# A change to a kernel

A Trainium2 kernel in raw Bass. Each change is traced through the code before it is run; then its result is given, and at the end why.

## The kernel

This version passes the check below. Parts that the changes do not touch are left out, as marked.

~~~python
from contextlib import ExitStack
import concourse.bass as bass
import numpy as np
from concourse import mybir
F32, R32, BF16 = mybir.dt.float32, mybir.dt.float32r, mybir.dt.bfloat16
ALU = mybir.AluOpType
ACT = mybir.ActivationFunctionType
AX = mybir.AxisListType
P = 128
IMAGES, SIDE, D = 8, 16, 256
SEQ = SIDE * SIDE
TOKENS = IMAGES * SEQ
TILES = TOKENS // P
KD = D // P
HEADS, DH = 16, 16
BLOCK = 512
# ... lines 17 to 21 left out
ROW = D + 4
TOP, PACK4 = 4, 2 * P
PAIRS = [(0, 0), (1, 0), (2, 0), (0, 1), (1, 1), (0, 2)]
STACK = len(PAIRS) * DH
SHIFT = 2
RING = 3
class Phase:
    def __init__(self, nc, name):
        self.nc, self.name, self.ctx, self.sems = nc, name, ExitStack(), []
    def sem(self, name):
        s = self.ctx.enter_context(self.nc.semaphore(f"{self.name}_{name}"))
        self.sems.append(s)
        return s
    def sbuf(self, name, shape, dt=F32):
        return self.ctx.enter_context(self.nc.sbuf_tensor(f"{self.name}_{name}", shape, dt))
# ... lines 37 to 48 left out
        self.eng, self.sem, self.n = eng, sem, 0
# ... lines 50 to 56 left out
        last = eng.matmul(out, lhs(a, k), rhs(b, k), start=i == 0, stop=i == len(terms) - 1)
# ... lines 58 to 60 left out
        last = eng.matmul(out, lhs(k), rhs(k), start=k == 0, stop=k == n_k - 1)
# ... lines 62 to 68 left out
def normalise(nc, G, name, norm, loads=(), splits=(), rests=True, stats_there=False, eps=1e-5):
    X, U, RT, ident, ps = G["X"], G["U"], G["RT"], G["ident"], G["psum"]
# ... lines 71 to 178 left out
        self.kind, self.phase = kind, Phase(nc, name)
        sb, sem = self.phase.sbuf, self.phase.sem
# ... lines 181 to 195 left out
def project(nc, G, name, jobs, scr_v=None, stacks=None):
    RT, QF, KF, ps = G["RT"], G["QF"], G["KF"], G["psum"]
    with Phase(nc, name) as ph:
# ... lines 199 to 224 left out
        with nc.Block() as block:
            @block.sync
            def _(sp):
                for n in range(STEPS):
                    _, _, vt, scr_q, scr_k, block = part_of(n)
                    tokens = slice(block * BLOCK, (block + 1) * BLOCK)
# ... lines 231 to 252 left out
            def _(pe):
                for n in range(STEPS):
                    W = part_of(n)[0]["raw"]
# ... lines 256 to 274 left out
            def _(act):
                for n in range(STEPS):
                    W = part_of(n)[0]
# ... lines 278 to 329 left out
def attend(nc, G, name, kind, vt, scr_q, scr_k, wo, bo=None, stacks=None, scr_v=None, scr_r=None, by_columns=False, stats=False):
    X, U, ident, ps, masks = G["X"], G["U"], G["ident"], G["psum"], G["mask"]
    softmax, rel, rows = kind != "linear", kind == "rel", kind == "rows"
    K = STACK + SHIFT if softmax else STACK
    PR = 8
    UNITS = 16
# ... lines 336 to 339 left out
    with Phase(nc, name) as ph:
        QS = ph.sbuf("q_stack", [P, RING, HEADS, SEQ], BF16) if rows else stacks.q
# ... lines 342 to 358 left out
        S = {n: ph.sem(n) for n in names}
# ... lines 360 to 382 left out
        with nc.Block() as block:
            @block.sync
            def _(sp):
# ... lines 386 to 402 left out
                def place_max(b, half):
# ... lines 404 to 406 left out
                    for part in range(2):
                        row = QS[STACK + part:STACK + part + 1, b % RING, half * 8:half * 8 + 8, :]
# ... lines 409 to 623 left out
            def _(dve):
# ... lines 625 to 635 left out
                def maxima(b, u):
                    dve.wait_ge(S["s_done"], index(b, UNITS, u + 1))
                    dve.tensor_reduce(MX[:, u // 8, :, u % 8], s_bank(u), AX.X, ALU.max).then_inc(S["s_used"], 1)
                def split_max(b, half, first=False):
# ... lines 640 to 643 left out
                    dve.tensor_scalar(MR[:, half, 0, :], bank, -1.0, None, ALU.mult).then_inc(S["neg_hi"], 1)
# ... lines 645 to 647 left out
                def mask(b, u):
                    dve.wait_ge(S["st_done"], index(b, TURNS, u // 2 + 1))
                    dve.tensor_tensor(PB[:, u % PR:u % PR + 2, :, 0:P], st_bank(u),
                                      masks[:].unsqueeze(1).to_broadcast([P, 2, 2, P]), ALU.mult).then_inc(S["probs"], 1)
                def normalise_context(b, t):
# ... lines 653 to 655 left out
                    if softmax:
                        dve.reciprocal(IV[:, t, :], src[:, :, DH]).then_inc(S["inv_ready"], 1)
                        dve.wait_ge(S["inv_ready"], index(b, 2, t + 1))
                        dve.tensor_tensor(dst, src[:, :, 0:DH], IV[:, t, :].unsqueeze(2).to_broadcast([P, HEADS, DH]),
                                          ALU.mult).then_inc(S["cn_ready"], 1)
                    else:
                        dve.tensor_copy(dst, src[:, :, 0:DH]).then_inc(S["cn_ready"], 1)
                def add_out(b):
                    dve.wait_ge(S["out_done"], b + 2)
                    dst = (U if rows else X)[:, bass.ds(2 * b, 2), :]
                    dve.tensor_tensor(dst, ps[:, 6, :].rearrange("p (t n) -> p t n", t=2), dst,
                                      ALU.add).then_inc(S["x_ready"], 1)
                    if stats:
                        dve.wait_ge(S["x_ready"], b + 2)
                        for t in range(2):
                            row = G["stats"][:, bass.ds(2 * b + t, 1), :].rearrange("p o n -> p (o n)")
                            src = (U if rows else X)[:, bass.ds(2 * b + t, 1), :].rearrange("p o n -> p (o n)")
                            dve.bn_stats(row, src).then_inc(S["stats"], 1)
# ... lines 674 to 748 left out
def attend_linear(nc, G, name, vt, scr_q, scr_k, wo, by_columns=False):
    X, ps, masks = G["X"], G["psum"], G["mask"]
    RING = 3
    PAIRS_OF = HEADS // 2
    HALF = HEADS // 2
    with Phase(nc, name) as ph:
        QS = ph.sbuf("q_stack", [P, RING, HEADS, SEQ], BF16)
# ... lines 756 to 763 left out
        S = {n: ph.sem(n) for n in names}
# ... lines 765 to 774 left out
        with nc.Block() as block:
# ... lines 776 to 786 left out
            def _(pe):
                def scores(b, p):
# ... lines 789 to 794 left out
                    for u in range(2):
                        for t in range(2):
                            tokens = slice(t * P, (t + 1) * P)
# ... lines 798 to 848 left out
            def _(dve):
                def add_out(b):
                    dve.wait_ge(S["out_done"], b + 1)
                    dst = X[:, 2 * b:2 * b + 2, :]
                    dve.tensor_tensor(dst, ps[:, 6, :].rearrange("p (t n) -> p t n", t=2), dst, ALU.add).then_inc(S["x_ready"], 1)
                for b in range(IMAGES):
                    for p in range(PAIRS_OF):
# ... lines 856 to 858 left out
                        dve.tensor_tensor(PB[:, 2 * p:2 * p + 2], st_bank(p),
                                          masks[:].unsqueeze(1).to_broadcast([P, 2, 2, P]), ALU.mult).then_inc(S["masked"], 1)
# ... lines 861 to 878 left out
def relative(nc, G, name, rel_h, rel_w, scr_r):
    QF, ps = G["QF"], G["psum"]
    with Phase(nc, name) as ph:
# ... lines 882 to 887 left out
        zeroed, done, ready = ph.sem("zeroed"), ph.sem("done"), ph.sem("ready")
# ... lines 889 to 891 left out
        UNITS = [(axis, t) for axis in range(2) for t in range(KD)]
        HALVES = 2 * len(UNITS)
# ... lines 894 to 903 left out
        with nc.Block() as block:
            @block.sync
            def _(sp):
                sp.wait_ge(zeroed, 2)
                for axis, table in enumerate((rel_h, rel_w)):
                    for j in range(8):
                        rows = slice(j * DH, (j + 1) * DH)
                        sp.dma_start(T[rows, axis, :, rows], table).then_inc(placed[axis], 16)
# ... lines 912 to 916 left out
                for s in spilled:
                    sp.wait_ge(s, 16 * HALVES // SLOTS)
            @block.tensor
            def _(pe):
                for u, (axis, t) in enumerate(UNITS):
                    pe.wait_ge(placed[axis], 16 * 8)
                    for g in range(4):
# ... lines 924 to 929 left out
                        last.then_inc(done, 1)
            @block.scalar
            def _(act):
                for u, (axis, t) in enumerate(UNITS):
                    if u >= 2:
                        act.wait_ge(rest1, 2 * (u - 1))
                    for g in range(4):
                        act.wait_ge(done, 4 * u + g + 1)
# ... lines 938 to 966 left out
def route(nc, G, name, wg, bias, n_exp, top, first_col, softmax, scr_g=None, packs=None, pack=PACK, halves=True):
    RT, GW, ident, ps = G["RT"], G["GW"], G["ident"], G["psum"]
    with Phase(nc, name) as ph:
# ... lines 970 to 979 left out
        loaded, done, ready, turned, chain, shifted, exped = (
            ph.sem(s) for s in ("loaded", "done", "ready", "turned", "chain", "shifted", "exped"))
# ... lines 982 to 984 left out
        masked, counted = ph.sem("masked"), ph.sem("counted")
# ... lines 986 to 996 left out
        GT = ph.sbuf("gates_t", [cols, TOKENS]) if scr_g is not None else None
        full = [P, TILES, n_exp, n_exp]
        with nc.Block() as block:
            @block.sync
            def _(sp):
# ... lines 1002 to 1004 left out
                if scr_g is not None:
                    sp.wait_ge(gates_ready, BLOCKS)
                    sp.dma_start(scr_g, GT[:]).then_inc(spilled, 16)
                    sp.wait_ge(spilled, 16)
            @block.tensor
            def _(pe):
                pe.wait_ge(loaded, 16 * (1 + (bias is not None)))
                for n in range(BLOCKS):
# ... lines 1013 to 1015 left out
                    last.then_inc(done, 1)
# ... lines 1017 to 1021 left out
                if packs:
# ... lines 1023 to 1028 left out
                    pe.matmul(ps[:, 6, 0:n], G["ones"][:], mask, start=True, stop=True).then_inc(counted, 1)
# ... lines 1030 to 1037 left out
            def _(act):
                for n in range(BLOCKS):
                    act.wait_ge(done, n + 1)
# ... lines 1041 to 1044 left out
                if scr_g is not None:
                    for n in range(BLOCKS):
                        act.wait_ge(gates_turned, n + 1)
                        act.activation(GT[:, n * BLOCK:(n + 1) * BLOCK], ps[0:cols, n, :], ACT.Copy).then_inc(gates_ready, 1)
            @block.vector
            def _(dve):
# ... lines 1051 to 1070 left out
                if packs:
                    link(dve.tensor_copy(MB[:], MK[:]))
                    dve.sem_inc(masked, 1)
                    dve.wait_ge(counted, 1)
# ... lines 1075 to 1114 left out
                    link(dve.tensor_reduce(G["gate_of_rank"][:, k, :], PK[:], AX.X, ALU.add))
# ... lines 1116 to 1119 left out
def shared(nc, G, name, w, n_exp, n_h, n_rest, rest, scr_g, scr_x, packs):
    X, U, RT, GW, ps = G["X"], G["U"], G["RT"], G["GW"], G["psum"]
# ... lines 1122 to 1129 left out
    UX = G["x_rows"]
# ... lines 1131 to 1134 left out
    def tiles(e):
# ... lines 1136 to 1140 left out
    with Phase(nc, name) as ph:
# ... lines 1142 to 1146 left out
        S = {n: ph.sem(n) for n in names}
        numbered, scattered = ph.sem("numbered"), ph.sem("scattered")
        ids = ph.sbuf("ids", [P, TILES], mybir.dt.int32)
# ... lines 1150 to 1155 left out
        with nc.Block() as block:
            @block.sync
            def _(sp):
                sp.dma_start(WR[:], w[n_exp]).then_inc(S["loaded"], 16)
                per_tile = P // rest
                for e in range(n_exp):
                    m, j = divmod(e, per_tile)
                    end = P if j == per_tile - 1 or e == n_exp - 1 else (j + 1) * rest
                    row = scr_g[e:e + 1, :].rearrange("o n -> (o n)").partition_broadcast(end - j * rest)
                    sp.dma_start(gates_of(m)[j * rest:end], row).then_inc(S["gates_loaded"], 16)
                sp.wait_ge(scattered, 16 * TOP * TILES)
            @block.tensor
            def _(pe):
# ... lines 1169 to 1175 left out
                def use_hidden(e, r, n, m):
                    s = slot(e, n, m)
                    pe.wait_ge(S["g_lo"], tile(e, n, m) + 1)
                    for t in range(TT):
                        if m == 0:
                            pe.wait_ge(S["added"], (e * BLOCKS + n) * TT + t + 1)
                        for i, (a, b) in enumerate(((0, 0), (0, 1), (1, 0))):
                            last = pe.matmul(ps[:, 4 + t, 0:D], GS[:, a, s, t * P:(t + 1) * P], down(r, b, m),
                                             start=m == 0 and i == 0, stop=m == tiles(e) - 1 and i == 2)
                        last.then_inc(S["used"], 1)
                def steps(e, r, n, before):
                    for m in range(tiles(e)):
# ... lines 1188 to 1190 left out
                        elif before:
                            use_hidden(*before, tiles(before[0]) - LAG + m)
# ... lines 1193 to 1201 left out
                for m in range(tiles(last_expert) - LAG, tiles(last_expert)):
                    use_hidden(last_expert, last_expert % 2, BLOCKS - 1, m)
            @block.scalar
            def _(act):
                def steps(e, r, n, splits):
                    for m in range(tiles(e)):
# ... lines 1208 to 1211 left out
                        if m == LAG - 1 and splits:
                            if not (isinstance(e, int) and e == 0):
                                act.wait_ge(S["used"], e * (BLOCKS * n_h * TT))
                            act.wait_ge(S["loaded"], e * 16 + 16)
                            q = slice(n * PART, (n + 1) * PART)
# ... lines 1217 to 1223 left out
            def _(dve):
                dve.sem_inc(S["hidden"], 2)
                dve.sem_inc(S["added"], TT)
                def add_out(e, n):
                    column = 0 if n_rest and is_last(e) else e
                    for t in range(TT):
                        dve.wait_ge(S["used"], (tile(e, n, tiles(e) - 1)) * TT + t + 1)
                        x, gate = X[:, n * TT + t, :], GW[:, n * TT + t, bass.ds(column, 1)]
                        dve.scalar_tensor_tensor(x, ps[:, 4 + t, 0:D], gate, x, ALU.mult, ALU.add).then_inc(S["added"], 1)
                def steps(e, n, before):
                    first = before is None
                    for m in range(tiles(e)):
                        c, s = tile(e, n, m), slot(e, n, m)
                        dve.wait_ge(S["silu"], c + 1)
                        if not first or m >= 2:
                            dve.wait_ge(S["g_lo"], c - 1)
                        if n_rest and is_last(e):
# ... lines 1241 to 1243 left out
                            dve.tensor_tensor(silu, silu, gates_of(m)[:, n * BLOCK:(n + 1) * BLOCK],
                                              ALU.mult).then_inc(S["gated"], 1)
                            dve.wait_ge(S["gated"], n * n_rest + m + 1)
                        dve.tensor_tensor(GF[:, s], ps[:, 2 * s + 1, :], SL[:, s], ALU.mult).then_inc(S["hidden"], 1)
                        if not first or m >= 2:
                            dve.wait_ge(S["used"], (c - 1) * TT)
# ... lines 1250 to 1254 left out
                    steps(e, 0, None if isinstance(e, int) and e == 0 else (e - 1, BLOCKS - 1))
                    for n in range(1, BLOCKS):
                        steps(e, n, (e, n - 1))
                expert(0, 0)
                expert(1, 1)
# ... lines 1260 to 1277 stand in the diff
                def steps(e, r, n, splits):
                    for m in range(tiles(e)):
                        s = slot(e, n, m)
                        pool.wait_ge(S["g_hi"], tile(e, n, m) + 1)
                        pool.tensor_tensor(GS[:, 1, s], GF[:, s], GS[:, 0, s], ALU.subtract).then_inc(S["g_lo"], 1)
                        if m == LAG - 1 and splits:
                            pool.wait_ge(S["w_hi"], e * PARTS + n + 1)
                            q = slice(n * PART, (n + 1) * PART)
                            pool.tensor_tensor(WS[:, 1 - r, 1, q], WR[:, q], WS[:, 1 - r, 0, q],
                                               ALU.subtract).then_inc(S["w_split"], 1)
                        scatter(2 * tile(e, n, m))
                        scatter(2 * tile(e, n, m) + 1)
# ... lines 1290 to 1292 left out
                expert(0, 0)
                expert(1, 1)
def streamed(nc, G, name, w, n_h, packs, scr_x, scr_y, out):
    X, ident, ps = G["X"], G["ident"], G["psum"]
    UP = 2 * KD * P
# ... lines 1298 to 1304 stand in the diff
        SU = ph.sbuf("up_split", [P, 2, 2, WU], R32)
        SD = ph.sbuf("down_split", [P, 2, 2, WD], R32)
        XT = ph.sbuf("x_pack", [P, RINGX, HALVES, ROW])
        XS = ph.sbuf("x_split", [P, 2, 2, KD, PACK4], R32)
        SL = ph.sbuf("silu", [P, 2, PACK4])
        hidden = ps[:, 3, 0:PACK4]
# ... lines 1311 to 1323 stand in the diff
            return SU[:, r, a, o:o + P]
        def down(r, a, m):
            return SD[:, r, a, m * D:(m + 1) * D]
        def tile_of(weights, m):
            return weights.rearrange("p (w m n) -> p w m n", w=2 * KD, m=n_h)[:, :, m, :]
# ... lines 1329 to 1332 left out
        with nc.Block() as block:
            @block.sync
            def _(sp):
                def load_weights(i):
                    r = i % 2
                    e = sp.value_load(G["pack_expert"][0:1, i:i + 1], min_val=0, max_val=w.shape[0] - 1)
                    row = w[bass.ds(e, 1)].rearrange("o p n -> (o p) n")
                    if i >= 2:
                        sp.wait_ge(S["up_lo"], (i - 1) * n_h)
                    sp.dma_start(RU[:, r], row[:, 0:WU]).then_inc(up_loaded[r], 16)
                    if i >= 2:
                        sp.wait_ge(S["down_lo"], (i - 1) * n_h)
                    sp.dma_start(RD[:, r], row[:, WU:WU + WD]).then_inc(down_loaded[r], 16)
# ... lines 1346 to 1352 stand in the diff
                load_weights(0)
# ... lines 1354 to 1381 stand in the diff
                    pe.wait_ge(x_loaded[i % RINGX], 16 * (i // RINGX + 1))
                    if i:
                        pe.wait_ge(S["x_lo"], i)
                    for j in range(HALVES):
                        for k in range(KD):
                            last = pe.transpose(turned()[:, k, j * P:(j + 1) * P],
                                                XT[:, i % RINGX, j, k * P:(k + 1) * P], ident[:])
# ... lines 1389 to 1400 left out
                def use_hidden(i, m):
                    c = i * n_h + m
                    pe.wait_ge(S["g_lo"], c + 1)
                    pe.wait_ge(S["down_lo"], c + 1)
                    if m == 0 and i >= 2:
                        pe.wait_ge(S["y_ready"], i - 1)
                    for t in range(HALVES):
# ... lines 1408 to 1410 left out
                    last.then_inc(S["used"], 1)
                turn_x(0)
                for i in range(packs):
                    for m in range(n_h):
# ... lines 1415 to 1418 left out
                        if c >= 0:
                            use_hidden(*divmod(c, n_h))
                for c in range(packs * n_h - LAG, packs * n_h):
                    use_hidden(*divmod(c, n_h))
            @block.scalar
            def _(act):
# ... lines 1425 to 1436 left out
                def high_down(i, m):
                    r, q = i % 2, slice(m * D, (m + 1) * D)
                    if m == 0:
                        act.wait_ge(down_loaded[r], 16 * (i // 2 + 1))
                    if i >= 2:
                        act.wait_ge(S["used"], (i - 2) * n_h + m + 1)
# ... lines 1443 to 1446 left out
                for i in range(packs):
                    for m in range(n_h):
# ... lines 1449 to 1457 left out
                        if c >= 2:
                            act.wait_ge(S["used"], c - 1)
# ... lines 1460 to 1463 left out
            def _(dve):
# ... lines 1465 to 1467 left out
                def low_down(i, m):
                    r, q = i % 2, slice(m * D, (m + 1) * D)
                    dve.wait_ge(S["down_hi"], i * n_h + m + 1)
                    dve.tensor_tensor(SD[:, r, 1, q], RD[:, r, q], SD[:, r, 0, q], ALU.subtract).then_inc(S["down_lo"], 1)
                def take_out(i):
# ... lines 1473 to 1480 stand in the diff
                        c = i * n_h + m
                        dve.wait_ge(S["silu"], c + 1)
                        if c:
                            dve.wait_ge(S["g_lo"], c)
                        dve.tensor_tensor(hidden, ps[:, c % 2, PACK4:2 * PACK4], SL[:, c % 2], ALU.mult).then_inc(S["hidden"], 1)
                        low_down(i, m)
                        if m == 2 and i + 1 < packs:
                            low_x(i + 1)
                        dve.wait_ge(S["g_hi"], c + 1)
                        dve.tensor_tensor(GS[:, 1, c % 2], hidden, GS[:, 0, c % 2], ALU.subtract).then_inc(S["g_lo"], 1)
# ... lines 1491 to 1504 stand in the diff
                    r = i % 2
                    pool.wait_ge(S["up_hi"], i * n_h + m + 1)
# ... lines 1507 to 1520 stand in the diff
                take_ids(1)
                for i in range(packs):
# ... lines 1523 to 1532 stand in the diff
    X, U, UX, W, ident, ps = G["X"], G["U"], G["x_rows"], G["w_all"], G["ident"], G["psum"]
    n_h = hidden // P
    UP = 2 * KD * hidden
    TURN, TAKE = 1, 2
    with Phase(nc, name) as ph:
        RINGX, AHEAD = 8, 5
        XT = ph.sbuf("x_pack", [P, RINGX, ROW])
# ... lines 1540 to 1543 left out
        Y = ph.sbuf("y_pack", [P, 3, D])
        ID = ph.sbuf("token_of_slot", [P, packs, 1], mybir.dt.uint32)
        scattered = [ph.sem(f"scattered{i}") for i in range(TILES)]
        x_loaded, y_stored = [ph.sem(f"x_loaded{r}") for r in range(RINGX)], [ph.sem(f"y_stored{r}") for r in range(3)]
        back = [ph.sem(f"back{i}") for i in range(4)]
        names = ["x_turned", "x_ready", "up_done", "silu", "hidden", "h_turned", "h_ready", "down_done", "y_ready", "id_ready",
                 "added", "stats"]
        S = {n: ph.sem(n) for n in names}
# ... lines 1552 to 1559 left out
        with nc.Block() as block:
            @block.sync
            def _(sp):
                def load_x(i):
                    if i >= RINGX:
                        sp.wait_ge(S["x_turned"], i - RINGX + 1)
                        sp.wait_ge(S["id_ready"], i - RINGX + 1)
                    sp.dma_start(XT[:, i % RINGX], scr_x[i * PACK:(i + 1) * PACK, :]).then_inc(x_loaded[i % RINGX], 16)
                for done in scattered:
                    sp.wait_ge(done, 16)
                for i in range(packs):
                    load_x(i)
                for r in range(3):
                    sp.wait_ge(y_stored[r], 16 * ((packs + 2 - r) // 3))
                for c in range(4):
                    tokens = slice(c * BLOCK, (c + 1) * BLOCK)
                    sp.dma_start(U[:, 4 * c:4 * c + 4, :], scr_y[tokens, :].rearrange("(t p) d -> p t d", p=P)).then_inc(back[c], 16)
            @block.tensor
            def _(pe):
# ... lines 1579 to 1582 left out
                def turn_x(i):
                    pe.wait_ge(x_loaded[i % RINGX], 16 * (i // RINGX + 1))
                    if i >= 2:
                        pe.wait_ge(S["x_ready"], i - 1)
                    for k in range(KD):
                        last = pe.transpose(x_bank(i)[:, k, :], XT[:, i % RINGX, k * P:(k + 1) * P], ident[:])
# ... lines 1589 to 1602 left out
                def use_hidden(i):
                    pe.wait_ge(S["h_ready"], i + 1)
                    if i >= 2:
                        pe.wait_ge(S["y_ready"], i - 1)
# ... lines 1607 to 1642 left out
            def _(dve):
                for i in range(packs + TAKE):
                    if i < packs:
# ... lines 1646 to 1648 left out
                        dve.tensor_tensor(GF[:, i % 2], up_bank(i)[:, 1, :], SL[:, i % 2], ALU.mult).then_inc(S["hidden"], 1)
                    if i >= TAKE:
                        j = i - TAKE
                        dve.wait_ge(S["down_done"], j + 1)
                        if j >= 3:
                            dve.wait_ge(y_stored[j % 3], 16 * (j // 3))
                        dve.tensor_copy(Y[:, j % 3], out_bank(j)).then_inc(S["y_ready"], 1)
                for t in range(TILES):
                    dve.wait_ge(back[t // 4], 16)
                    dve.tensor_tensor(X[:, t, :], X[:, t, :], U[:, t, :], ALU.add).then_inc(S["added"], 1)
                    if stats:
                        dve.wait_ge(S["added"], t + 1)
                        dve.bn_stats(G["stats"][:, t, :], X[:, t, :]).then_inc(S["stats"], 1)
            @block.gpsimd
            def _(pool):
                pool.wait_ge(G["emptied"], 16)
                for t in range(TILES):
                    slot = bass.IndirectOffsetOnAxis(ap=G["slots"][:, 0, t:t + 1], axis=0)
                    pool.indirect_dma_start(scr_x, slot, UX[:, t, :], None, bounds_check=packs * PACK - 1,
                                            oob_is_err=False).then_inc(scattered[t], 16)
                def take_ids(i):
                    pool.wait_ge(x_loaded[i % RINGX], 16 * (i // RINGX + 1))
                    pool.tensor_copy(ID[:, i], XT[:, i % RINGX, D:D + 1]).then_inc(S["id_ready"], 1)
                for i in range(AHEAD):
                    take_ids(i)
                for i in range(packs):
                    if i + AHEAD < packs:
                        take_ids(i + AHEAD)
                    pool.wait_ge(S["id_ready"], i + 1)
                    pool.wait_ge(S["y_ready"], i + 1)
                    token = bass.IndirectOffsetOnAxis(ap=ID[:, i, :], axis=0)
                    pool.indirect_dma_start(scr_y, token, Y[:, i % 3, :], None, bounds_check=TOKENS - 1,
                                            oob_is_err=False).then_inc(y_stored[i % 3], 16)
def program(nc, A, out):
    scr = {n: nc.dram_tensor(f"scr_{n}", [3, D, TOKENS], BF16, kind="Internal").ap() for n in ("q0", "k0", "q1", "k1")}
    scr["r"] = nc.dram_tensor("scr_r", [6, D, TOKENS], BF16, kind="Internal").ap()
    scr["g"] = nc.dram_tensor("scr_g", [9, TOKENS], F32, kind="Internal").ap()
    packs2 = TOKENS // PACK + ROUTED - 1
# ... lines 1687 to 1693 stand in the diff
        def sb(name, shape, dt=F32):
            return ctx.enter_context(nc.sbuf_tensor(name, shape, dt))
        G = {"X": sb("x_tokens", [P, TILES, D]), "U": sb("u_tokens", [P, TILES, D]), "ident": sb("ident", [P, P]),
             "group_avg": sb("group_avg", [P, P]), "mask": sb("mask", [P, 2, P]),
             "stats": sb("stats", [P, TILES, 6]), "where": sb("where", [STACK, SEQ], BF16), "before": sb("before", [P, 8, 8]),
             "lower": sb("lower", [P, P], BF16), "ones": sb("ones", [P, P], BF16), "count": sb("count", [P, packs4]), "empty": sb("empty_row", [P, ROW])}
        G["psum"] = ctx.enter_context(nc.psum_tensor("psum", [P, 8, 512], F32))
        X = G["X"]
        with Phase(nc, "load") as ph:
# ... lines 1703 to 1708 stand in the diff
                def _(sp):
                    sp.dma_start(X[:], A["x"].rearrange("b (t y) x c -> (y x) (b t) c", t=2)).then_inc(loaded, 16)
                    sp.dma_start(G["ident"][:], A["c_ident"]).then_inc(loaded, 16)
                    sp.dma_start(G["group_avg"][:], A["c_group"]).then_inc(loaded, 16)
                    sp.dma_start(G["mask"][:], A["c_mask"]).then_inc(loaded, 16)
                    for i in range(len(PAIRS)):
                        sp.dma_start(where32[i:i + len(PAIRS) * (DH - 1) + 1:len(PAIRS), :],
                                     A["c_where"][i * DH:(i + 1) * DH, :]).then_inc(loaded, 16)
                    sp.dma_start(G["before"][:], A["c_before"]).then_inc(loaded, 16)
                @block.gpsimd
# ... lines 1719 to 1730 stand in the diff
                    dve.tensor_copy(G["where"][:], where32[:]).then_inc(cast, 1)
        fill = ctx.enter_context(Phase(nc, "fill"))
        filled = fill.sem("filled")
        vs = ExitStack()
        def values_tensor(name):
            vs.close()
            G["v0"] = vs.enter_context(nc.sbuf_tensor(name, [P, TILES, D], F32)) if name else None
        def attention_inputs(queries=None):
# ... lines 1739 to 1741 left out
            for n in ("RT", "KF") if queries is not None else ("RT", "QF", "KF"):
                G[n] = part.enter_context(nc.sbuf_tensor(f"{n}_{nc.next_id()}", [P, KD, TOKENS], F32))
            return part
        def projection(part, name, wqkv, bias=None):
            def sb(n, shape, dt=F32):
                return part.enter_context(nc.sbuf_tensor(f"{name}_{n}", shape, dt))
# ... lines 1748 to 1758 left out
        with attention_inputs() as part:
# ... lines 1760 to 1762 left out
            project(nc, G, "p0", [(W0, True, G["v0"], scr["q0"], scr["k0"]), (W1, False, G["U"], scr["q1"], scr["k1"])])
        attend_linear(nc, G, "a0", G["v0"], scr["q0"], scr["k0"], A["L0_conv_w_out0"], by_columns=True)
        attend_linear(nc, G, "a1", G["U"], scr["q1"], scr["k1"], A["L0_conv_w_out1"])
        stacks = Stacks(nc, G, "s2", "rel")
        with attention_inputs(G["U"]) as part:
# ... lines 1768 to 1770 left out
            project(nc, G, "p2", [(W, False, G["v0"], scr["q0"], scr["k0"])], stacks=stacks)
            relative(nc, G, "r2", A["rel_h"], A["rel_w"], scr["r"])
        attend(nc, G, "a2", "rel", G["v0"], scr["q0"], scr["k0"], A["L1_conv_proj_w"], A["L1_conv_proj_b"], stacks, scr_r=scr["r"],
               stats=True)
        stacks.phase.__exit__(None, None, None)
        stacks = Stacks(nc, G, "s3", "rows")
        with attention_inputs() as part:
# ... lines 1778 to 1780 left out
            project(nc, G, "p3", [(W, False, G["v0"], scr["q0"], scr["k0"])], scr["v"], stacks)
        attend(nc, G, "a3", "rows", G["v0"], scr["q0"], scr["k0"], A["L2_attn_wo"], A["L2_attn_bo"], stacks, scr_v=scr["v"])
        stacks.phase.__exit__(None, None, None)
        values_tensor(None)
        with ExitStack() as part:
            G["GW"] = part.enter_context(nc.sbuf_tensor("gates4", [P, TILES, ROUTED], F32))
            G["slots"] = part.enter_context(nc.sbuf_tensor("slots4", [P, 1, TILES], mybir.dt.uint32))
            G["pack_expert"] = part.enter_context(nc.sbuf_tensor("pack_expert4", [P, packs2], mybir.dt.int32))
            UX = G["x_rows"] = part.enter_context(nc.sbuf_tensor("x_rows4", [P, TILES, ROW], F32))
            W = G["w_all"] = part.enter_context(nc.sbuf_tensor("w_all4", [P, ROUTED, A["w_ffn2"].shape[2]], F32))
            outer = part.enter_context(Phase(nc, "w4"))
            G["w_loaded"], G["emptied"] = outer.sem("w_loaded"), outer.sem("emptied")
            empty = scr["x2"].rearrange("(a p) d -> p a d", p=P)
            ahead = [(empty, G["empty"][:].unsqueeze(1).to_broadcast([P, packs2, ROW]), G["emptied"])]
            ahead += [(W[:, e, :], A["w_ffn2"][e], G["w_loaded"]) for e in range(ROUTED)]
            ahead += [(scr["x4"].rearrange("(a p) d -> p a d", p=P),
                       G["empty"][:].unsqueeze(1).to_broadcast([P, packs4 * PACK4 // P, ROW]), filled)]
            affine_norm(nc, G, "f3", A["L2_attn_gamma"], A["L2_attn_beta"], ahead, UX)
            with nc.sbuf_tensor("x_norm4", [P, KD, TOKENS], F32) as RT:
                G["RT"] = RT
                rows = dict(G, U=UX[:, :, 0:D])
                normalise(nc, rows, "n4", "layer")
                route(nc, G, "g4", A["L2_ffn_Wg"], None, ROUTED, 1, 0, False, packs=packs2, halves=False)
            routed(nc, G, "e4", FFN2_HIDDEN, packs2, scr["x2"], scr["y2"], stats=True)
# ... lines 1805 to 1814 left out
        with ExitStack() as part:
            def sb(name, shape, dt=F32):
                return part.enter_context(nc.sbuf_tensor(name, shape, dt))
# ... lines 1818 to 1822 left out
            G["gate_of_rank"] = sb("gate_of_rank6", [P, TOP, TILES])
            G["pack_expert"] = sb("pack_expert6", [P, packs4], mybir.dt.int32)
            UX = G["x_rows"] = sb("x_rows6", [P, TILES, ROW])
# ... lines 1826 to 1835 left out
def affine_norm(nc, G, name, gamma, beta, ahead, rows, eps=1e-5):
    X, U = G["X"], G["U"]
    with Phase(nc, name) as ph:
        GB = ph.sbuf("gamma_beta", [P, 2, D])
        ids = ph.sbuf("ids", [P, TILES], mybir.dt.int32)
        numbered = ph.sem("numbered")
# ... lines 1842 to 1846 left out
        with nc.Block() as block:
# ... lines 1848 to 1858 left out
            def _(dve):
# ... lines 1860 to 1869 left out
                for t in range(TILES):
                    dve.scalar_tensor_tensor(U[:, t, :], U[:, t, :], MV[:, t, 0:1], GB[:, 0, :], ALU.subtract,
                                             ALU.mult).then_inc(scaled, 1)
                dve.wait_ge(std_ready, 1)
                inverse_root(dve, link, SD[:], VE[:], RS[:], TM[:])
                for t in range(TILES):
                    dve.wait_ge(scaled, t + 1)
                    dve.wait_ge(with_beta, t + 1)
                    dve.scalar_tensor_tensor(X[:, t, :], U[:, t, :], RS[:, t:t + 1], X[:, t, :], ALU.mult,
                                             ALU.add).then_inc(chain, 1)
            @block.gpsimd
            def _(pool):
                pool.iota(ids[:], [[P, TILES]], base=0, channel_multiplier=1).then_inc(numbered, 1)
                pool.memset(rows[:, :, D + 1:ROW], 0.0).then_inc(numbered, 1)
                pool.wait_ge(numbered, 2)
                pool.tensor_copy(rows[:, :, D], ids[:]).then_inc(numbered, 1)
                pool.wait_ge(loaded, 32)
                for t in range(TILES):
                    pool.tensor_tensor(X[:, t, :], X[:, t, :], GB[:, 1, :], ALU.add).then_inc(with_beta, 1)
# ... lines 1889 to 1897 left out
    same = (i[:, None] // SIDE == i[None, :] // SIDE).astype(np.float32) / SIDE
# ... lines 1899 to 1913 left out
    n_h, rest = divmod(hidden, P)
# ... lines 1915 to 1937 left out
~~~

## The check

Each version is built for the chip and then run in the instruction-level simulator with its race detector on. The run must end, and the outputs must be finite and agree with the reference within bounds. A version can fail by a data race, a semaphore race, a deadlock, NaN or inf, wrong values, a read of memory that it has not written, or a refusal by the build. The simulator fills memory that was never written with NaN and refuses most reads of bytes that still belong to an earlier tile.

## Change 1, to the kernel above

~~~diff
--- before.py
+++ after.py
@@ -1260,18 +1260,18 @@
                 add_out(last_expert, BLOCKS - 1)
             @block.gpsimd
             def _(pool):
-                pool.iota(ids[:], [[TOP * P, TILES]], base=0, channel_multiplier=TOP).then_inc(numbered, 1)
-                pool.memset(UX[:, :, D + 1:ROW], 0.0).then_inc(numbered, 1)
+                pool.iota(ids[:], [[P, TILES]], base=0, channel_multiplier=1).then_inc(numbered, 1)
+                pool.memset(UX[:, :, D + 2:ROW], 0.0).then_inc(numbered, 1)
                 pool.wait_ge(numbered, 2)
                 pool.tensor_copy(UX[:, :, D], ids[:]).then_inc(numbered, 1)
-                pool.wait_ge(numbered, 3)
                 pool.wait_ge(G["emptied"], 16)
                 def scatter(i):
                     k, t = divmod(i, TILES)
-                    if k and t == 0:
-                        pool.wait_ge(scattered, 16 * i)
-                        pool.tensor_scalar(UX[:, :, D], UX[:, :, D], 1.0, None, ALU.add).then_inc(numbered, 1)
-                        pool.wait_ge(numbered, 3 + k)
+                    if t == 0:
+                        if k:
+                            pool.wait_ge(scattered, 16 * i)
+                        pool.tensor_copy(UX[:, :, D + 1], G["gate_of_rank"][:, k, :]).then_inc(numbered, 1)
+                        pool.wait_ge(numbered, 4 + k)
                     slot = bass.IndirectOffsetOnAxis(ap=G["slots"][:, k, t:t + 1], axis=0)
                     pool.indirect_dma_start(scr_x, slot, UX[:, t, :], None, bounds_check=packs * PACK4 - 1,
                                             oob_is_err=False).then_inc(scattered, 16)
@@ -1298,7 +1298,6 @@
     WU, WD = n_h * UP, n_h * D
     LAG, RINGX = 2, 4
     HALVES = PACK4 // P
-    CHUNK = 2
     with Phase(nc, name) as ph:
         RU = ph.sbuf("up_raw", [P, 2, WU])
         RD = ph.sbuf("down_raw", [P, 2, WD])
@@ -1311,13 +1310,12 @@
         GS = ph.sbuf("hidden_split", [P, 2, 2, PACK4], R32)
         Y = ph.sbuf("y_pack", [P, 2, HALVES, D])
         ID = ph.sbuf("row_of_slot", [P, packs, HALVES, 1], mybir.dt.uint32)
-        YB = ph.sbuf("y_back", [P, 4, CHUNK, TOP, D])
+        GT = ph.sbuf("gate_of_slot", [P, packs, HALVES])
         up_loaded, down_loaded = ([ph.sem(f"{n}{r}") for r in range(2)] for n in ("up_loaded", "down_loaded"))
         y_stored = [ph.sem(f"y_stored{r}") for r in range(2)]
         x_loaded = [ph.sem(f"x_loaded{r}") for r in range(RINGX)]
-        back = [ph.sem(f"back{r}") for r in range(4)]
         names = ["x_turned", "x_hi", "x_lo", "up_hi", "up_lo", "down_hi", "down_lo", "up_done", "silu", "hidden", "g_hi",
-                 "g_lo", "used", "y_ready", "id_ready", "added", "stored"]
+                 "g_lo", "used", "y_ready", "id_ready", "seeded", "stored"]
         S = {n: ph.sem(n) for n in names}
         def up(r, a, k, m, which):
             o = which * (WU // 2) + k * n_h * P + m * P
@@ -1346,7 +1344,7 @@
                 def load_x(i):
                     if i >= RINGX:
                         sp.wait_ge(S["x_turned"], i - RINGX + 1)
-                        sp.wait_ge(S["id_ready"], HALVES * (i - RINGX + 1))
+                        sp.wait_ge(S["id_ready"], 2 * (i - RINGX + 1))
                     src = scr_x[i * PACK4:(i + 1) * PACK4, :].rearrange("(j p) d -> p j d", p=P)
                     sp.dma_start(XT[:, i % RINGX], src).then_inc(x_loaded[i % RINGX], 16)
                 load_x(0)
@@ -1354,28 +1352,18 @@
                 load_x(1)
                 load_weights(1)
                 load_x(2)
+                sp.dma_start(scr_y[0:TOKENS, :].rearrange("(t p) d -> p t d", p=P), X[:]).then_inc(S["seeded"], 16)
+                sp.dma_start(scr_y[TOKENS:TOKENS + P, :], G["empty"][:, 0:D]).then_inc(S["seeded"], 16)
                 for i in range(2, packs):
                     if i + 1 < packs:
                         load_x(i + 1)
                     load_weights(i)
                 for r in range(2):
                     sp.wait_ge(y_stored[r], 16 * HALVES * ((packs + 1 - r) // 2))
-                tokens = scr_y.rearrange("(t p k) d -> p t k d", p=P, k=TOP)
-                rows = out.rearrange("b (t y) x c -> (y x) (b t) c", t=2)
-                for c in range(TILES // CHUNK):
-                    tiles = slice(c * CHUNK, (c + 1) * CHUNK)
-                    if c >= 4:
-                        sp.wait_ge(S["added"], (c - 3) * CHUNK * TOP)
-                    sp.dma_start(YB[:, c % 4], tokens[:, tiles]).then_inc(back[c % 4], 16)
-                    if c >= 3:
-                        done = slice((c - 3) * CHUNK, (c - 2) * CHUNK)
-                        sp.wait_ge(S["added"], (c - 2) * CHUNK * TOP)
-                        sp.dma_start(rows[:, done], X[:, done, :]).then_inc(S["stored"], 16)
-                for c in range(TILES // CHUNK - 3, TILES // CHUNK):
-                    done = slice(c * CHUNK, (c + 1) * CHUNK)
-                    sp.wait_ge(S["added"], (c + 1) * CHUNK * TOP)
-                    sp.dma_start(rows[:, done], X[:, done, :]).then_inc(S["stored"], 16)
-                sp.wait_ge(S["stored"], 16 * (TILES // CHUNK))
+                sums = scr_y[0:TOKENS, :].rearrange("(p r) d -> p (r d)", p=P)
+                rows = out.rearrange("b y x c -> (b y x) c").rearrange("(p r) d -> p (r d)", p=P)
+                sp.dma_start(rows, sums).then_inc(S["stored"], 16)
+                sp.wait_ge(S["stored"], 16)
             @block.tensor
             def _(pe):
                 def turn_x(i):
@@ -1473,8 +1461,10 @@
                     dve.wait_ge(S["used"], (i + 1) * n_h)
                     if i >= 2:
                         dve.wait_ge(y_stored[i % 2], 16 * HALVES * (i // 2))
+                    dve.wait_ge(S["id_ready"], 2 * (i + 1))
                     banks = ps[:, 4 + 2 * (i % 2):6 + 2 * (i % 2), 0:D]
-                    dve.tensor_copy(Y[:, i % 2], banks).then_inc(S["y_ready"], 1)
+                    dve.tensor_tensor(Y[:, i % 2], banks, GT[:, i].unsqueeze(2).to_broadcast([P, HALVES, D]),
+                                      ALU.mult).then_inc(S["y_ready"], 1)
                 low_x(0)
                 for i in range(packs):
                     for m in range(n_h):
@@ -1491,14 +1481,6 @@
                         if m == LAG and i:
                             take_out(i - 1)
                 take_out(packs - 1)
-                for t in range(TILES):
-                    c, j = divmod(t, CHUNK)
-                    dve.wait_ge(back[c % 4], 16 * (c // 4 + 1))
-                    for k in range(TOP):
-                        if k:
-                            dve.wait_ge(S["added"], t * TOP + k)
-                        dve.scalar_tensor_tensor(X[:, t, :], YB[:, c % 4, j, k, :], G["gate_of_rank"][:, k, t:t + 1], X[:, t, :],
-                                                 ALU.mult, ALU.add).then_inc(S["added"], 1)
             @block.gpsimd
             def _(pool):
                 def low_up(i, m):
@@ -1507,14 +1489,20 @@
                     pool.tensor_tensor(tile_of(SU[:, r, 1], m), tile_of(RU[:, r], m), tile_of(SU[:, r, 0], m), ALU.subtract).then_inc(S["up_lo"], 1)
                 def take_ids(i):
                     pool.wait_ge(x_loaded[i % RINGX], 16 * (i // RINGX + 1))
-                    for j in range(HALVES):
-                        pool.tensor_copy(ID[:, i, j], XT[:, i % RINGX, j, D:D + 1]).then_inc(S["id_ready"], 1)
+                    pool.tensor_copy(ID[:, i, :, 0], XT[:, i % RINGX, :, D]).then_inc(S["id_ready"], 1)
+                    pool.tensor_copy(GT[:, i, :], XT[:, i % RINGX, :, D + 1]).then_inc(S["id_ready"], 1)
                 def scatter(i, j):
-                    pool.wait_ge(S["id_ready"], i * HALVES + j + 1)
+                    pool.wait_ge(S["id_ready"], 2 * (i + 1))
                     pool.wait_ge(S["y_ready"], i + 1)
+                    if j:
+                        pool.wait_ge(y_stored[i % 2], 16 * (HALVES * (i // 2) + j))
+                    elif i:
+                        pool.wait_ge(y_stored[(i - 1) % 2], 16 * HALVES * ((i - 1) // 2 + 1))
+                    else:
+                        pool.wait_ge(S["seeded"], 32)
                     row = bass.IndirectOffsetOnAxis(ap=ID[:, i, j, :], axis=0)
-                    pool.indirect_dma_start(scr_y, row, Y[:, i % 2, j, :], None, bounds_check=TOP * TOKENS - 1,
-                                            oob_is_err=False).then_inc(y_stored[i % 2], 16)
+                    pool.indirect_dma_start(scr_y, row, Y[:, i % 2, j, :], None, bounds_check=TOKENS + P - 1,
+                                            compute_op=ALU.add).then_inc(y_stored[i % 2], 16)
                 for m in range(n_h):
                     low_up(0, m)
                 take_ids(0)
@@ -1523,10 +1511,13 @@
                     for m in range(n_h):
                         if i + 1 < packs:
                             low_up(i + 1, m)
-                        if i and m >= n_h - HALVES:
-                            scatter(i - 1, m - n_h + HALVES)
+                        if m == 1 and i >= 2:
+                            scatter(i - 2, 1)
+                        if m == 3 and i:
+                            scatter(i - 1, 0)
                         if m == 1 and i + 2 < packs:
                             take_ids(i + 2)
+                scatter(packs - 2, 1)
                 for j in range(HALVES):
                     scatter(packs - 1, j)
 def routed(nc, G, name, hidden, packs, scr_x, scr_y, stats=False):
@@ -1687,7 +1678,7 @@
     scr["x2"] = nc.dram_tensor("scr_x2", [packs2 * PACK, ROW], F32, kind="Internal").ap()
     packs4 = TOP * TOKENS // PACK4 + ROUTED - 1
     scr["x4"] = nc.dram_tensor("scr_x4", [packs4 * PACK4, ROW], F32, kind="Internal").ap()
-    scr["y4"] = nc.dram_tensor("scr_y4", [TOP * TOKENS, D], F32, kind="Internal").ap()
+    scr["y4"] = nc.dram_tensor("scr_y4", [TOKENS + P, D], F32, kind="Internal").ap()
     scr["y2"] = nc.dram_tensor("scr_y2", [TOKENS, D], F32, kind="Internal").ap()
     scr["v"] = nc.dram_tensor("scr_v", [TOKENS, D], F32, kind="Internal").ap()
     with ExitStack() as ctx:
@@ -1703,6 +1694,7 @@
             where32 = ph.sbuf("where32", [STACK, SEQ])
             steps = ph.sbuf("steps", [P, P], mybir.dt.int32)
             counts = ph.sbuf("counts", [P, packs4], mybir.dt.int32)
+            spare = ph.sbuf("spare", [P, 1], mybir.dt.int32)
             loaded, cast, counted = ph.sem("loaded"), ph.sem("cast"), ph.sem("counted")
             with nc.Block() as block:
                 @block.sync
@@ -1719,12 +1711,14 @@
                 def _(pool):
                     pool.iota(steps[:], [[1, P]], base=0, channel_multiplier=-1).then_inc(counted, 1)
                     pool.iota(counts[:], [[1, packs4]], base=0, channel_multiplier=0).then_inc(counted, 1)
+                    pool.iota(spare[:], [[1, 1]], base=TOKENS, channel_multiplier=1).then_inc(counted, 1)
                 @block.vector
                 def _(dve):
                     dve.memset(G["ones"][:], 1.0).then_inc(cast, 1)
                     dve.memset(G["empty"][:, 0:D], 0.0).then_inc(cast, 1)
-                    dve.memset(G["empty"][:, D:ROW], 2.0 * TOP * TOKENS).then_inc(cast, 1)
-                    dve.wait_ge(counted, 2)
+                    dve.memset(G["empty"][:, D + 1:ROW], 0.0).then_inc(cast, 1)
+                    dve.wait_ge(counted, 3)
+                    dve.tensor_copy(G["empty"][:, D:D + 1], spare[:]).then_inc(cast, 1)
                     dve.tensor_scalar(G["lower"][:], steps[:], 0.5, None, ALU.is_gt).then_inc(cast, 1)
                     dve.tensor_copy(G["count"][:], counts[:]).then_inc(cast, 1)
                     dve.wait_ge(loaded, 16 * (5 + len(PAIRS)))
~~~

### Trace

1. Hunks in order.
- `shared`, GpSimd: `ids` becomes the token number; the memset starts at `D + 2`; `pool.wait_ge(numbered, 3)` goes; each rank copies `gate_of_rank[:, k, :]` into `UX[:, :, D + 1]` and waits on `numbered` at `4 + k`.
- `streamed`: `CHUNK`, `YB`, `back`, `added` go; `GT` [128, packs, 2] and `seeded` come.
- `load_x`: the `id_ready` count is written with 2.
- SP: two DMAs seed `scr_y`; the tail is one DRAM-to-DRAM copy into `out`.
- `take_out`: waits on `id_ready`, multiplies banks 4 to 7 by `GT`; the gated add loop goes.
- GpSimd: `take_ids` makes two copies; `scatter` accumulates, gains waits and loses `oob_is_err=False`; the call order changes.
- `scr_y4` shrinks to 2176 rows.
- Load phase: `spare` iota; `empty[:, D]` becomes 2048 + p, later columns 0; `counted` waits for 3.

2. `numbered` in `shared`. Iota gives 1, memset 2, and the wait for 2 passes. The copy into column D gives 3. `scatter(0)` copies into column D + 1, giving 4, and waits for 4. Is column D written before the first DMA without the wait for 3? Value 4 needs all four increments issued so far, so both copies are complete. The two copies have no wait on `numbered` between them. They write columns 256 and 257 and neither reads the other's output, so the rule in the Trainium skill page "GPSIMD Engine Reference", that consecutive instructions are no barrier between cores, finds no shared byte.
For k = 1 (i = 16): wait `scattered` 256, copy gives 5, wait 5. For k = 3 (i = 48): wait 768, copy gives 7, wait 7. At each `scattered` wait exactly i DMAs are issued, so 16·i is the full count and column D + 1 is no longer being read. Column D + 1 is first written at k = 0, ahead of the first read. `gate_of_rank` is written in `route` by the `tensor_reduce` line, an earlier phase.

3. The empty row. `spare` holds 2048 to 2175. `dve.wait_ge(counted, 3)` is the full count of three iotas. The three VectorE writes to `empty` cover columns 0:256, 257:260 and 256, which are disjoint. `cast` gains one increment; no printed line waits on it. In `routed`, `bounds_check=TOKENS - 1` with `oob_is_err=False` still drops 2048 to 2175. The fill broadcasts `empty` through `(a p) d`, so scratch row r holds 2048 + r mod 128 and gate 0. `load_x` reads `(j p) d`, so partition p of an unfilled slot carries 2048 + p. The largest is 2175 = `TOKENS + P - 1`, inside the new bound.

4. `id_ready`. `take_ids(i)` adds 2, so packs 0..i total 2(i + 1). Order: `take_ids(0)`, `take_ids(1)`, then `take_ids(i + 2)` at m = 1 of trip i. All new waits use even values: `load_x(4)` waits for 2, `take_out(0)` for 2, `scatter(3, j)` for 8. Could pack i + 1's first copy stand in for pack i's second? Only GpSimd increments this semaphore, and the Trainium skill page "PSUM — Partial Sum Buffer" gives its queue as strict FIFO, with an instruction complete only once all eight cores finish; value 2(i + 1) covers both copies. `GT[:, i]` is written once, before its single read. The `tensor_tensor` has one PSUM input and one SBUF broadcast input, which VectorE allows.

5. Scatter order. Trip 1: m = 3, `scatter(0, 0)`. Trip 2: m = 1, `scatter(0, 1)`; m = 3, `scatter(1, 0)`. Trip packs − 1: (packs − 3, 1), (packs − 2, 0). Tail: (packs − 2, 1), (packs − 1, 0), (packs − 1, 1). Every pair occurs once provided n_h ≥ 4; the value of n_h is left out.

6. `y_stored` counts.
- (0,0): `seeded` 32, both seed DMAs. `y_stored0` reaches 16.
- (0,1): waits `y_stored0` 16·(0 + 1) = 16, then 32.
- (1,0): waits `y_stored0` 32·(0 + 1) = 32. `y_stored1` reaches 16.
- (1,1): waits `y_stored1` 16, then 32.
- (2,0): waits `y_stored1` 32. `y_stored0` reaches 48.
- (2,1): waits 16·(2 + 1) = 48, then 64.
- (5,0): waits `y_stored0` 32·3 = 96, packs 0, 2, 4. (5,1): waits `y_stored1` 16·(4 + 1) = 80.
Each wait equals the total issued on that semaphore, so one scatter is in flight at a time. The Trainium skill page "DMA: Bandwidth & Descriptors" demands this wait between accumulating DMAs, and unique indices within one. A pack loads one expert's weights and a token meets an expert once; empty slots have 2048 + p, distinct per partition. Accumulation issues from GpSimd, the permitted queue. Whether the builder takes `compute_op` on an indirect DMA, the printed lines do not show.

7. Can a later increment blur `dve.wait_ge(y_stored[i % 2], 32 * (i // 2))`? `take_out(2)` waits for 32; the next increment is `scatter(2, 0)`, which waits on `y_ready` 3, raised by that same `take_out(2)`. So 32 is exact, and `Y[:, 0]` has been read before it is overwritten.

8. Cycles. `scatter(i - 1, 0)` at GpSimd (i, 3) needs `take_out(i - 1)` at VectorE (i, 2). That needs `used` i·n_h and, from its place at VectorE (i, 2), up tiles (i, 0..2), made by `low_up(i, ·)` in trip i − 1. It needs pack i − 3's scatters, issued by (i − 1, 1), and `take_ids(i - 1)`, issued in trip i − 3. All lie earlier in GpSimd's stream. `take_ids(i + 2)` needs `load_x(i + 2)`, behind `load_weights(i)` on SP, with `id_ready` 2(i − 1) from `take_ids(i - 2)`: earlier too. The seed DMAs wait on nothing. The last three scatters need `take_out(packs - 2)` and `take_out(packs - 1)`, which need only earlier scatters. No cycle forms.

9. Seeds and tail. `X` is only read in `streamed` now, since its writer loop is gone. Row t·128 + p of `scr_y` receives `X[p, t]`, and `ids` gives p + 128t, the same numbering. Rows 2048 to 2175 are seeded with zeros, so no accumulate reads unwritten DRAM. `X` is loaded as `(y x) (b t)` with y split `(t y)`: flat token b·256 + t·128 + p = 128·(2b + t) + p, which matches `(b y x)` of `out`. Both sides are [128, 4096]. The final waits `16 * HALVES * ((packs + 1 - r) // 2)` are full counts, and the chain ties them to `seeded`. Empty slots have zero input and gate 0, adding 0 to spare rows. SBUF shrinks by `YB`, 32 KiB.

10. Weighing. No traced step gives a fault. The riskiest new access is the accumulate into `scr_y`, closed by `pool.wait_ge(S["seeded"], 32)` and the chained `y_stored` waits. Residual risks are the builder's handling of `compute_op`, n_h below 4, and the dropped wait for 3, which `pool.wait_ge(numbered, 4 + k)` covers. The version is expected to pass.

Verdict before the run: it passes the check (chance of passing: 72 in 100).

### Result

The version passed the check. It also gave the right result on a Trainium2 chip.

## Why change 1 passed

A near version failed with a data race:

~~~text
RaceCondition: Single-core race (core 0)
READ(scr_y4) without proper synchronization with prior op WRITE(scr_y4) that updates e6_y_stored1 to 80, but this READ only waited on e6_y_stored1 >= 64 since its last clear or decrement (64 increments before that are not counted). Both are SDMA packets (numbered per (queue, engine) ring, over the whole run, in the order their producers registered them): prior is packet #113 on SWDGE queue 0 (qPoolDynamic) engine 8; current is packet #114 on SWDGE queue 0 (qPoolDynamic) engine 8: same ring (engine 8), but no packet from #113 up to (not including) #114 carries DMB, and a bit on the later packet [cut]
[cut]
~~~

From that version to this one:

~~~diff
--- before.py
+++ after.py
@@ -1495,9 +1495,10 @@
                     pool.wait_ge(S["id_ready"], 2 * (i + 1))
                     pool.wait_ge(S["y_ready"], i + 1)
-                    if j == 0:
-                        if i:
-                            pool.wait_ge(y_stored[(i - 1) % 2], 16 * HALVES * ((i - 1) // 2 + 1))
-                        else:
-                            pool.wait_ge(S["seeded"], 32)
+                    if j:
+                        pool.wait_ge(y_stored[i % 2], 16 * (HALVES * (i // 2) + j))
+                    elif i:
+                        pool.wait_ge(y_stored[(i - 1) % 2], 16 * HALVES * ((i - 1) // 2 + 1))
+                    else:
+                        pool.wait_ge(S["seeded"], 32)
                     row = bass.IndirectOffsetOnAxis(ap=ID[:, i, j, :], axis=0)
                     pool.indirect_dma_start(scr_y, row, Y[:, i % 2, j, :], None, bounds_check=TOKENS + P - 1,
@@ -1511,8 +1512,11 @@
                         if i + 1 < packs:
                             low_up(i + 1, m)
-                        if i and m >= n_h - HALVES:
-                            scatter(i - 1, m - n_h + HALVES)
+                        if m == 1 and i >= 2:
+                            scatter(i - 2, 1)
+                        if m == 3 and i:
+                            scatter(i - 1, 0)
                         if m == 1 and i + 2 < packs:
                             take_ids(i + 2)
+                scatter(packs - 2, 1)
                 for j in range(HALVES):
                     scatter(packs - 1, j)
~~~

The riskiest place is the new accumulate into `scr_y`: `compute_op=ALU.add` makes each `scatter` read its destination rows and write them later. The rule comes from the Trainium skill page "DMA: Bandwidth & Descriptors": an accumulating DMA beside another access of the same bytes must wait for the earlier DMA's semaphore, and a shared queue gives no order. The two halves of one pack do share bytes: an unfilled slot on partition p carries row 2048 + p in both halves.

The line that keeps this right is `pool.wait_ge(y_stored[i % 2], 16 * (HALVES * (i // 2) + j))` under `if j:`. The near version waited only under `if j == 0:`. Its message names no pack, but its counts fit `scatter(5, 0)` and `scatter(5, 1)`: packs 1 and 3 bring `y_stored1` to 64, `scatter(5, 0)` raises it to 80, and the reader was ordered only after 64. The new line asks for 16·(2·2 + 1) = 80. Message and page agree that one ring does not order the pair. The passing kernel before the change had no such wait; it copied plainly to rows numbered per token and rank and dropped empty slots with `oob_is_err=False`. The shared rows are likely spare rows that `out` never reads; the near version on a chip: not run.

The trace in hindsight. The forecast was right. Step 6 decided it: the chained `y_stored` waits leave one accumulate in flight, and its 80 for (5,1) is the value in the near version's message. Step 4 credits the rule that an instruction is complete only once all eight cores finish to the PSUM page; it stands in "GPSIMD Engine Reference". The trace did not state that both halves of a pack can name the same spare row, which is what makes the `j` wait necessary. Steps 5 and 8 rested on n_h ≥ 4, step 2 on the partly printed `route`, step 3 on no unprinted wait on `cast`, and step 6 on one expert per pack. The result settles the doubts on `compute_op` for an indirect DMA, on n_h, and on the dropped `pool.wait_ge(numbered, 3)`.

To carry over. When a plain indirect scatter becomes an accumulating one, list the destination rows that two DMAs can share, spare rows for empty slots included, and check that each DMA waits for the full semaphore count of the one before it, also between the halves of one pack.
